# A change to a kernel

A Trainium2 kernel in raw Bass. Each change is traced through the code before it is run; then its result is given, and at the end why.

## The inputs

From the reference program:

~~~python
kernel_name = 'mk_macaron_d1_jaxref_r4_4761e6'
_drawn_inputs = setup_inputs
def setup_inputs(seed: int=0):
    np.random.seed(seed)
    _w = jnp.asarray
    def _L0_attn_setup():
        import jax, jax.numpy as jnp
        import numpy as np
        H = 256
        B_SZ = 4
        L = 512
        key = jax.random.key(seed)
        ks = jax.random.split(key, 7)
        s_in = 1.0 / np.sqrt(H)
        x = jax.random.normal(ks[0], (B_SZ, L, H), dtype=jnp.float32)
        W_proj = jax.random.uniform(ks[1], (4 * H, H), minval=-s_in, maxval=s_in, dtype=jnp.float32)
        W_delta = jax.random.uniform(ks[2], (H, H), minval=-s_in, maxval=s_in, dtype=jnp.float32)
        b_delta = jax.random.uniform(ks[3], (H,), minval=-s_in, maxval=s_in, dtype=jnp.float32)
        A = 0.02 * jax.random.normal(ks[4], (1, 1, H), dtype=jnp.float32)
        Bp = 0.02 * jax.random.normal(ks[5], (1, H, 1), dtype=jnp.float32)
        D = jnp.ones((1,), dtype=jnp.float32)
        return {'x': x, 'W_proj': W_proj, 'A': A, 'Bp': Bp, 'D': D, 'W_delta': W_delta, 'b_delta': b_delta}
    _L0_attn_in = _L0_attn_setup()
    def _L0_ffn_setup():
        import math
        import jax, jax.numpy as jnp
        import numpy as np
        CAPACITY_FACTOR = 1.25
        key = jax.random.key(seed)
        ks = jax.random.split(key, 5)
        B, S, H, F, E = (4, 1024, 256, 256, 32)
        scale_in = 1.0 / math.sqrt(H)
        scale_mid = 1.0 / math.sqrt(F)
        return {'x': jax.random.normal(ks[0], (B, S, H), dtype=jnp.float32), 'w_router': jax.random.normal(ks[1], (H, E), dtype=jnp.float32) * scale_in, 'w_gate': jax.random.normal(ks[2], (E, H, F), dtype=jnp.float32) * scale_in, 'w_up': jax.random.normal(ks[3], (E, H, F), dtype=jnp.float32) * scale_in, 'w_down': jax.random.normal(ks[4], (E, F, H), dtype=jnp.float32) * scale_mid}
    _L0_ffn_in = _L0_ffn_setup()
    _d = {'L0_attn_x': _L0_attn_in['x'], 'L0_attn_W_proj': _L0_attn_in['W_proj'], 'L0_attn_A': _L0_attn_in['A'], 'L0_attn_Bp': _L0_attn_in['Bp'], 'L0_attn_D': _L0_attn_in['D'], 'L0_attn_W_delta': _L0_attn_in['W_delta'], 'L0_attn_b_delta': _L0_attn_in['b_delta'], 'L0_ffn_w_router': _L0_ffn_in['w_router'], 'L0_ffn_w_gate': _L0_ffn_in['w_gate'], 'L0_ffn_w_up': _L0_ffn_in['w_up'], 'L0_ffn_w_down': _L0_ffn_in['w_down']}
    _x0 = _d['L0_attn_x']
    _d['L0_attn_x'] = jax.random.normal(jax.random.fold_in(jax.random.key(seed), 1), (8, 2048, 256), dtype=_x0.dtype)
    del _x0
    return _d
def setup_inputs(seed=0):
    import zlib
    import numpy as np
    out = dict(_drawn_inputs(seed))
    spreads = {}
    factors = {}
    for name, (base, spread) in spreads.items():
        noise = np.random.default_rng([zlib.crc32(name.encode()), seed]).standard_normal(out[name].shape)
        drawn = base * np.exp(spread * noise) if base else spread * noise
        out[name] = jnp.asarray(drawn.astype(out[name].dtype))
    for name, factor in factors.items():
        out[name] = (out[name] * factor).astype(out[name].dtype)
    return out
~~~

## The kernel

This version passes the check below. Parts that the changes do not touch are left out, as marked.

~~~python
from contextlib import ExitStack
import concourse.bass as bass
from concourse import mybir
ALU = mybir.AluOpType
ACT = mybir.ActivationFunctionType
AX = mybir.AxisListType.X
F32 = mybir.dt.float32
F32R = mybir.dt.float32r
BF16 = mybir.dt.bfloat16
U32 = mybir.dt.uint32
P = 128
H = 256
HC = H // P
E = 32
F = 256
BATCH, SEQ = 8, 2048
T = BATCH * SEQ
NT = T // P
TB = SEQ // P
CAP = -(-5 * T // (4 * E))
ET = CAP // P
DROP = E * CAP
CH = 2
NC = TB // CH
NU = BATCH * NC
# ... lines 26 to 29 left out
R_ID, R_A, R_B, R_G = H, H + 1, H + 2, H + 3
RW = H + 4
BIG = 3 << 20
XR = 3
# ... lines 34 to 37 left out
class Count:
    def __init__(self, sem, credit=0):
        self.sem, self.credit = sem, credit
    def at(self, n):
        assert n + self.credit >= 1
        return n + self.credit
    def grant(self, eng):
        eng.sem_inc(self.sem, self.credit)
class Links:
    def __init__(self, sem):
        self.sem, self.n = sem, 0
    def next(self):
        self.n += 1
        return self.n
def macaron(nc, x, w_proj0, w_delta_t, w_c, w_c_t, w_r_t, a_vec, b_vec, d_vec, b_delta,
            w_router, w_gate, w_up, w_down, c_f32, c_bf16, c_u32, out):
    with ExitStack() as ctx:
        names = [0]
        def sb(shape, dt=F32, stack=ctx, name="t"):
            names[0] += 1
            return stack.enter_context(nc.sbuf_tensor(f"{name}_{names[0]}", shape, dt))
        def sem(name):
            names[0] += 1
            return ctx.enter_context(nc.semaphore(f"{name}_{names[0]}"))
# ... lines 62 to 65 left out
        x1_rows = nc.dram_tensor("x1_rows", [T, H], F32, kind="Internal").ap()
        slots1 = nc.dram_tensor("slots1", [DROP, RW], F32, kind="Internal").ap()
        slots2 = nc.dram_tensor("slots2", [DROP, RW], F32, kind="Internal").ap()
        ps = ctx.enter_context(nc.psum_tensor("ps", [P, 8, 512], F32))
        NF = 128 + 32 + 8 + ET
        CF = sb([P, NF], name="cf")
        CB = sb([P, 256], BF16, name="cb")
        TOK = sb([P, NT], U32, name="tok")
# ... lines 74 to 82 left out
        REV = CF[:, 128:160]
        NHALF = CF[:, 160:168]
        PLACE = CF[:, 168:168 + ET]
        TRI = CB[:, 0:128]
        ONES = CB[:, 128:256]
        def mid(ap, n):
            return ap.unsqueeze(1).to_broadcast([P, n, ap.shape[1]])
        def last(ap, k):
            return ap.unsqueeze(2).to_broadcast([P, ap.shape[1], k])
        class Stream:
            X = sb([P, XR, TB, H], F32, name="x")
            SLOTS = 4 * XR
            loaded = [sem(f"x_in{k}") for k in range(4 * XR)]
            stored = [sem(f"x_out{k}") for k in range(4 * XR)]
            def __init__(self, turn, src, dst):
                self.first = turn * NQ4
                self.src = src.rearrange("(q j p) d -> q p j d", p=P, j=4)
                self.dst = dst.rearrange("(q j p) d -> q p j d", p=P, j=4)
# ... lines 101 to 107 left out
            def load(self, sp, q):
                use, slot = divmod(q + self.first, self.SLOTS)
                if use:
                    sp.wait_ge(self.stored[slot], 16 * use)
                sp.dma_start(self.quarter(q), self.src[q]).then_inc(self.loaded[slot], 16)
            def arrived(self, eng, q):
                use, slot = divmod(q + self.first, self.SLOTS)
                eng.wait_ge(self.loaded[slot], 16 * (use + 1))
            def store(self, sp, q, based):
                sp.wait_ge(based.sem, based.at(2 * q + 2))
                sp.dma_start(self.dst[q], self.quarter(q)).then_inc(self.stored[(q + self.first) % self.SLOTS], 16)
            def all_stored(self, sp):
                for k in range(self.SLOTS):
                    sp.wait_ge(self.stored[k], 16 * len(range(k, self.first + NQ4, self.SLOTS)))
        class Tail:
            def __init__(self, stack, tag, turn_banks, logit_banks, count_bank, groups, stream, slots):
                self.bt, self.bl, self.bc = turn_banks, logit_banks, count_bank
                self.groups, self.stream, self.slots = groups, stream, slots
                self.group_of = [g for g, (lo, hi) in enumerate(groups) for _ in range(lo, hi)]
                s = lambda shape, dt=F32, name="r": sb(shape, dt, stack, name)
                gt = CH * max(hi - lo for lo, hi in groups)
                self.bs = s([P, 2, gt, 6])
                self.mv = s([P, 2, gt, 2])
                self.rb, self.nb, self.ve, self.mn = (s([P, 2, TB]) for _ in range(4))
                self.s1, self.s2 = s([P, 2, TB]), s([P, 2, TB])
                self.xn = s([P, XR, TB, RW], F32, "xn")
                self.xt = s([P, 2, HC, CH, P])
                self.d = s([P, TB, E])
                self.cand = s([P, TB, E])
                self.oh = s([P, TB, E], BF16)
                self.small = s([P, 9, TB])
                self.slot = s([P, XR, TB], U32)
                self.carry = s([P, E], BF16)
                self.cr = s([P, E])
                self.stats_in = count(f"{tag}_bn")
                self.stats = count(f"{tag}_stats")
                self.rdone = count(f"{tag}_rstd", 2)
                self.scaled = count(f"{tag}_scaled")
                self.normed = count(f"{tag}_normed", NC + 1)
                self.based = count(f"{tag}_based", NC + 1)
                self.turned = count(f"{tag}_turned")
                self.evac = count(f"{tag}_evac", 2)
                self.logits = count(f"{tag}_logits", 2)
                self.shifted = count(f"{tag}_shifted", 2)
                self.chosen = count(f"{tag}_chosen")
                self.expd = count(f"{tag}_exp")
                self.ohd = count(f"{tag}_onehot")
                self.cnt = count(f"{tag}_count")
                self.cread = count(f"{tag}_count_read")
                self.carried = count(f"{tag}_carried")
                self.ready = count(f"{tag}_slots", 2)
                self.total = sem(f"{tag}_total")
                self.scattered = [sem(f"{tag}_scattered{k}") for k in range(XR)]
                self.pool_links = Links(sem(f"{tag}_pool"))
                self.post_links = Links(sem(f"{tag}_post"))
            def dve_setup(self, dve):
                self.shifted.grant(dve)
                self.ready.grant(dve)
                dve.memset(self.carry[:], 0.0).then_inc(self.carried.sem, 1)
            def dve_stats(self, dve, n):
                lo = self.groups[self.group_of[n]][0]
                for j in range(CH):
                    ins = dve.bn_stats(self.bs[:, self.group_of[n] % 2, CH * (n - lo) + j, :],
                                       self.stream.tile(CH * n + j))
                ins.then_inc(self.stats_in.sem, 1)
            def dve_aggr(self, dve, g):
                lo, hi = self.groups[g]
                dve.wait_ge(self.rdone.sem, self.rdone.at(g - 1))
                dve.wait_ge(self.stats_in.sem, self.stats_in.at(hi))
# ... lines 177 to 182 left out
            def pool_rstd(self, pool, g):
                lo, hi = self.groups[g]
                t, r, n = lo // NC, lo // NC % 2, CH * (hi - lo)
                k = slice(CH * lo % TB, CH * lo % TB + n)
                if lo % NC == 0:
                    pool.wait_ge(self.ready.sem, self.ready.at(t - 1))
                    pool.wait_ge(self.normed.sem, self.normed.at(NC * (t - 1)))
                    pool.wait_ge(self.based.sem, self.based.at(NC * (t - 1)))
                pool.wait_ge(self.stats.sem, self.stats.at(g + 1))
                apart(pool)
                links = self.pool_links
                nc.gpsimd.tensor_scalar(self.ve[:, r, k], self.mv[:, g % 2, 0:n, 1], EPS, None, ALU.add)
                nc.gpsimd.tensor_scalar(self.mn[:, r, k], self.mv[:, g % 2, 0:n, 0], -1.0, None,
                                        ALU.mult).then_inc(links.sem, 1)
                pool.wait_ge(links.sem, links.next())
                apart(pool)
                nc.gpsimd.tensor_tensor(self.rb[:, r, k], self.ve[:, r, k], NHALF[:, 0:n],
                                        ALU.pow).then_inc(links.sem, 1)
                pool.wait_ge(links.sem, links.next())
                apart(pool)
                nc.gpsimd.tensor_tensor(self.nb[:, r, k], self.mn[:, r, k], self.rb[:, r, k],
                                        ALU.mult).then_inc(self.rdone.sem, 1)
# ... lines 205 to 207 left out
                nc.gpsimd.tensor_scalar(self.s2[:, r, k], self.nb[:, r, k], 0.5, None,
                                        ALU.mult).then_inc(self.scaled.sem, 1)
            def pool_base(self, pool, n):
                t = n // NC
                pool.wait_ge(self.normed.sem, self.normed.at(n + 1))
                pool.wait_ge(self.scaled.sem, self.scaled.at(self.group_of[n] + 1))
                apart(pool)
                for j in range(CH):
                    k = CH * n % TB + j
                    x_t = self.stream.tile(CH * n + j)
# ... lines 218 to 225 stand in the diff
                        out=self.slots, out_offset=bass.IndirectOffsetOnAxis(ap=self.slot[:, t % XR, k:k + 1], axis=0),
                        in_=self.xn[:, t % XR, k, :], in_offset=None, bounds_check=DROP - 1, oob_is_err=False,
                    ).then_inc(self.scattered[t % XR], 16)
            def all_scattered(self, pool):
                for k in range(XR):
                    pool.wait_ge(self.scattered[k], 16 * TB * len(range(k, BATCH, XR)))
# ... lines 232 to 234 left out
            def act_norm(self, act, n):
                t = n // NC
                if n % NC == 0 and t >= XR:
                    act.wait_ge(self.scattered[t % XR], 16 * TB * (t // XR))
# ... lines 239 to 245 left out
            def act_evac(self, act, n):
                act.wait_ge(self.turned.sem, self.turned.at(n + 1))
                act.wait_ge(self.logits.sem, self.logits.at(n - 1))
                act.copy(self.xt[:, n % 2].rearrange("p a b c -> p (a b c)"),
                         ps[:, self.bt[n % len(self.bt)], :]).then_inc(self.evac.sem, 1)
            def act_base(self, act, n):
                t = n // NC
# ... lines 253 to 255 left out
                for j in range(CH):
                    k = CH * n % TB + j
                    x_t = self.stream.tile(CH * n + j)
# ... lines 259 to 267 stand in the diff
                pe.wait_ge(self.normed.sem, self.normed.at(n + 1))
                pe.wait_ge(self.evac.sem, self.evac.at(n + 1 - len(self.bt)))
                for j in range(CH):
                    for h in range(HC):
                        o = (h * CH + j) * P
                        ins = pe.transpose(ps[:, self.bt[n % len(self.bt)], o:o + P],
                                           self.xn[:, n // NC % XR, CH * n % TB + j, h * P:(h + 1) * P], IDENT)
                ins.then_inc(self.turned.sem, 1)
            def pe_logits(self, pe, n):
                t = n // NC
                pe.wait_ge(self.evac.sem, self.evac.at(n + 1))
                if n % NC == 0:
                    pe.wait_ge(self.shifted.sem, self.shifted.at(t + 1 - len(self.bl)))
                for j in range(CH):
                    k = CH * n % TB + j
                    for h in range(HC):
# ... lines 284 to 304 stand in the diff
                free = self.cand[:].rearrange("p t e -> p (t e)")[:, 0:E * ET].rearrange("p (e k) -> p e k", k=ET)
                dve.wait_ge(self.total, 1)
                dve.tensor_tensor(free, mid(PLACE, E), last(ps[:, self.bc, 0:E], ET), ALU.is_ge).then_inc(links.sem, 1)
                dve.wait_ge(links.sem, links.next())
# ... lines 309 to 349 stand in the diff
                    dve.tensor_tensor(self.carry[:], self.carry[:], self.cr[:], ALU.add).then_inc(self.carried.sem, 1)
                    dve.wait_ge(links.sem, links.next())
                    dve.scalar_tensor_tensor(t2, t1, float(DROP - 1 - BIG), acc, ALU.add, ALU.mult).then_inc(links.sem, 1)
                    dve.scalar_tensor_tensor(row[:, :, R_G], gt, 0.5, acc, ALU.mult, ALU.mult)
# ... lines 354 to 363 stand in the diff
            with ExitStack() as st:
                stream = Stream(0, x, x1_rows)
                groups = []
                for t in range(BATCH):
                    w = 2 if t in (0, BATCH - 1) else 4
                    groups += [(NC * t + lo, NC * t + lo + w) for lo in range(0, NC, w)]
                tail = Tail(st, "p1", (0, 1), (2, 3), 4, groups, stream, slots1)
                LEAD, POST, SCATTER, BASE = 4, 9, 13, 3
                s_const = sem("const_in")
                s_w = sem("w_in")
                s_prep, s_prepd = sem("prep"), sem("prep_done")
                WIN = sb([P, 6, H], F32, st, "win")
                DV = sb([P, 1], F32, st, "dv")
                WT = sb([P, 2, H], F32, st, "wt")
                block = st.enter_context(nc.Block())
                @block.sync
                def _(sp):
                    sp.dma_start(CF[:], c_f32).then_inc(s_const, 16)
                    for q in range(4):
                        stream.load(sp, q)
                    sp.dma_start(CB[:], c_bf16).then_inc(s_const, 16)
                    sp.dma_start(TOK[:], c_u32).then_inc(s_const, 16)
# ... lines 386 to 392 left out
                    for n in range(NFILL):
                        fill(sp, 0, slots1, n)
                        if n % 2 == 1 and n // 2 < 4:
                            stream.load(sp, 8 + n // 2)
                    for q in range(NQ4):
                        stream.store(sp, q, tail.based)
                        if q >= 1 and q - 1 + 4 * XR < NQ4:
                            stream.load(sp, q - 1 + 4 * XR)
                    stream.all_stored(sp)
                @block.gpsimd
                def _(pool):
# ... lines 404 to 426 stand in the diff
                            tail.act_evac(act, S - 1)
                        if 0 <= S - BASE < NU:
                            tail.act_base(act, S - BASE)
                @block.vector
# ... lines 431 to 440 stand in the diff
                                    if n % 2 == 0:
                                        stream.arrived(dve, n // 2)
                                    tail.dve_stats(dve, n)
                                tail.dve_aggr(dve, g)
                        if S == 2:
                            dve.wait_ge(s_prep, 1)
                            dve.tensor_copy(WT[:], ps[:, 5, :].rearrange("p (a b) -> p a b", a=2)).then_inc(s_prepd, 1)
                            dve.tensor_scalar(WIN[:, 4:6, :], WIN[:, 4:6, :], DV[:, 0:1], None,
                                              ALU.mult).then_inc(s_prepd, 1)
# ... lines 450 to 453 left out
                            dve.tensor_tensor(WA[:, 2:4, :], WT[:], WA[:, 0:2, :].bitcast(F32),
                                              ALU.subtract).then_inc(s_prepd, 1)
                            dve.tensor_tensor(WA[:, 6:8, :], WIN[:, 4:6, :], WA[:, 4:6, :].bitcast(F32),
                                              ALU.subtract).then_inc(s_prepd, 1)
                    tail.dve_empty(dve)
                @block.tensor
# ... lines 460 to 466 stand in the diff
                                for j in range(HC):
# ... lines 468 to 475 stand in the diff
                            tail.pe_logits(pe, S - 1)
                    tail.pe_total(pe)
        NQ = (ET + 1) // 2
# ... lines 479 to 497 left out
        def experts(turn, slots, rows):
            with ExitStack() as st:
# ... lines 500 to 513 left out
                def _(sp):
                    views = [w.rearrange("e (a p) f -> e p a f", p=P) for w in (w_gate, w_up, w_down)]
                    slot_rows = slots.rearrange("(e k p) d -> e p k d", p=P, k=ET)
                    def weights(e):
                        sp.wait_ge(wlo.sem, wlo.at(3 * e))
                        for k, v in enumerate(views):
                            sp.dma_start(WRAW[:, 2 * k:2 * k + 2, :], v[e % E]).then_inc(w_in, 16)
                    def slots_in(e):
# ... lines 522 to 525 left out
                        sp.dma_start(XG[:, e % GR], slot_rows[e % E]).then_inc(xg_in[e % GR], 16)
# ... lines 527 to 607 left out
                def _(dve):
# ... lines 609 to 611 left out
                    def split_w(e, k):
                        dve.wait_ge(whi.sem, whi.at(3 * e + k + 1))
                        w = slice(2 * k, 2 * k + 2)
                        dve.tensor_tensor(WS[:, e % 2, 1, w], WRAW[:, w], WS[:, e % 2, 0, w].bitcast(F32),
                                          ALU.subtract).then_inc(wlo.sem, 1)
                    def x_lo(e, q):
# ... lines 618 to 620 left out
                        dve.tensor_tensor(XS[:, 1, :, s], o, XS[:, 0, :, s].bitcast(F32),
                                          ALU.subtract).then_inc(xlo.sem, 1)
                    def h_lo(e, m):
# ... lines 624 to 626 left out
                        dve.tensor_tensor(HS[:, 1, f, s], HF[:, m % 2, :], HS[:, 0, f, s].bitcast(F32),
                                          ALU.subtract).then_inc(hlo.sem, 1)
# ... lines 629 to 653 left out
                    for e in range(first, end):
                        more = e + 1 < end
                        for m in range(5):
                            if m < 4:
                                dve.wait_ge(silu.sem, silu.at(4 * e + m + 1))
                                dve.wait_ge(hlo.sem, hlo.at(4 * e + m - 1))
                                dve.tensor_tensor(HF[:, m % 2, :], ps[:, 3 + 2 * (m % 2), 0:SL], SG[:, m % 2, :],
                                                  ALU.mult).then_inc(hm.sem, 1)
# ... lines 662 to 679 left out
                def _(pe):
# ... lines 681 to 702 left out
                    for e in range(first, end):
# ... lines 704 to 719 left out
                        for q in range(NQ):
# ... lines 721 to 724 left out
                            for j in range(widths[q] // P):
                                ins = product(
                                    ps[:, 6 + (NQ * e + q) % 2, j * H:(j + 1) * H],
# ... lines 728 to 731 left out
        def attention():
            with ExitStack() as st:
                BG, BX, BY, BC = 0, 1, 3, 7
                BZ = (2, 6)
                stream = Stream(1, x1_rows, out)
                groups = [(2 * q, 2 * q + 2) for q in range(NQ4)]
                tail = Tail(st, "p3", (4,), (5,), BC, groups, stream, slots2)
                s = lambda shape, dt=F32, name="a": sb(shape, dt, st, name)
                WC, WCT = s([P, HC, H]), s([P, HC, H])
                VEC = s([P, 6, HC])
                A1, B1, BD, NBD, ABD = (VEC[:, k, :] for k in range(5))
                RA, NA, VEA, MNA = (s([P, 2, TB]) for _ in range(4))
                BSA, MVA = s([P, 2, 4, 6]), s([P, 2, 4, 2])
                XA = s([P, TB, H + 1])
# ... lines 746 to 774 left out
                f_links = Links(sem("a_factors"))
                log_links = Links(sem("b_act"))
                block = st.enter_context(nc.Block())
# ... lines 778 to 784 stand in the diff
                def _(sp):
                    for q in range(4):
                        stream.load(sp, q)
                    for dst, src in ((WC, w_c), (WCT, w_c_t)):
                        sp.dma_start(dst[:], src.rearrange("(a p) e -> p a e", p=P)).then_inc(s_w, 16)
                    for k, v in enumerate((a_vec, b_vec, b_delta)):
                        sp.dma_start(VEC[:, k, :], v).then_inc(s_w, 16)
                    for q in range(4, 4 * XR):
                        stream.load(sp, q)
                    for q in range(NQ4):
                        stream.store(sp, q, tail.based)
                        if q >= 1 and q - 1 + 4 * XR < NQ4:
# ... lines 797 to 799 left out
                def _(pool):
# ... lines 801 to 803 left out
                    def a_rstd(p):
                        a, r = p // 4, p // 4 % 2
                        if p % 4 == 0:
                            pool.wait_ge(normed.sem, normed.at(NC * (a - 1)))
# ... lines 808 to 811 left out
                        nc.gpsimd.tensor_scalar(MNA[:, r, k], MVA[:, p % 2, :, 0], -1.0, None,
                                                ALU.mult).then_inc(a_links.sem, 1)
                        pool.wait_ge(a_links.sem, a_links.next())
# ... lines 815 to 817 left out
                        pool.wait_ge(a_links.sem, a_links.next())
                        apart(pool)
                        nc.gpsimd.tensor_tensor(NA[:, r, k], MNA[:, r, k], RA[:, r, k],
                                                ALU.mult).then_inc(rstd.sem, 1)
                    for S in range(FIRST, LAST + NC):
                        for n in at(S, A_STATS):
# ... lines 824 to 831 stand in the diff
                            if n % 2 == 1:
                                tail.pool_rstd(pool, n // 2)
                    tail.all_scattered(pool)
                @block.scalar
                def _(act):
# ... lines 837 to 842 left out
                    def a_norm(n):
                        a, c = n // NC, n % NC
                        if a >= 1:
                            act.wait_ge(b_turned.sem, b_turned.at(n - NC + 1))
# ... lines 847 to 853 left out
                    def x_hi(n):
                        act.wait_ge(b_turned.sem, b_turned.at(n + 1))
                        act.wait_ge(residual_done.sem, residual_done.at(n - 2))
                        act.copy(XS[:, n % 3, 0].rearrange("p a b -> p (a b)"), ps[:, BX, :]).then_inc(x_hi_done.sem, 1)
                    def softplus(n):
# ... lines 859 to 865 left out
                        act.wait_ge(log_links.sem, log_links.next())
                        act.activation(AB[:, n % 2], AB[:, n % 2], ACT.Exp, scale=-1.0).then_inc(log_links.sem, 1)
                        act.wait_ge(log_links.sem, log_links.next())
                        act.activation(AB[:, n % 2], AB[:, n % 2], ACT.Ln, bias=1.0).then_inc(log_done.sem, 1)
                    def d_a(n):
                        act.wait_ge(softplus_done.sem, softplus_done.at(n + 1))
                        act.wait_ge(residual_done.sem, residual_done.at(n - 1))
                        for h in range(HC):
                            ins = act.activation(YT[:, n % 2, h, :], AB[:, n % 2, h, :], ACT.Exp,
                                                 bias=ABD[:, h:h + 1], scale=A1[:, h:h + 1])
                        ins.then_inc(da_done.sem, 1)
                    for S in range(FIRST, LAST):
                        for n in at(S, NORM):
                            tail.act_norm(act, n)
                        for n in at(S, PLUS):
# ... lines 881 to 888 stand in the diff
                            tail.act_evac(act, n)
                        for n in at(S, A_NORM):
                            a_norm(n)
                @block.vector
                def _(dve):
# ... lines 894 to 898 left out
                    dve.tensor_scalar(NBD, BD, -1.0, None, ALU.mult).then_inc(s_set, 1)
                    dve.tensor_tensor(ABD, A1, BD, ALU.mult).then_inc(s_set, 1)
# ... lines 901 to 913 left out
                    def a_sums(a):
                        dve.wait_ge(gram_done.sem, gram_done.at(NC * a + NC))
                        dve.tensor_copy(GS[:], ps[:, BG, 0:NG]).then_inc(gram_read.sem, 1)
                    def a_factors(a):
                        dve.wait_ge(sums_done.sem, sums_done.at(a + 1))
                        dve.wait_ge(residual_done.sem, residual_done.at(NC * (a - 1)) if a >= 1 else 1)
# ... lines 920 to 929 left out
                        dve.wait_ge(f_links.sem, f_links.next())
                        dve.tensor_tensor(uv[:, 2, 1:2], uv[:, 2, 1:2], uv[:, 3, 0:1], ALU.add).then_inc(f_links.sem, 1)
                        dve.wait_ge(f_links.sem, f_links.next())
                        dve.tensor_tensor(uv[:, 0, :], uv[:, 2, :], B1, ALU.mult)
                        dve.tensor_tensor(uv[:, 1, :], sums[:, P:P + HC], B1, ALU.mult).then_inc(sums_read.sem, 1)
# ... lines 935 to 939 left out
                    def x_lo(n):
                        dve.wait_ge(x_hi_done.sem, x_hi_done.at(n + 1))
                        dve.tensor_tensor(XS[:, n % 3, 1].rearrange("p a b -> p (a b)"), ps[:, BX, :],
                                          XS[:, n % 3, 0].bitcast(F32).rearrange("p a b -> p (a b)"),
                                          ALU.subtract).then_inc(x_lo_done.sem, 1)
# ... lines 945 to 959 left out
                    def x_new(n):
                        dve.wait_ge(residual_done.sem, residual_done.at(n + 1))
                        x_t = stream.pair(n).rearrange("p a b -> p (a b)")
                        dve.tensor_tensor(x_t, x_t, ps[:, BY, :], ALU.add).then_inc(x_added.sem, 1)
                    for S in range(FIRST, LAST):
                        for n in at(S, DELTA):
                            x_lo(n)
                        for a in batches(S, 1):
                            a_sums(a)
                        for a in batches(S, 2):
# ... lines 970 to 977 stand in the diff
                        for n in at(S, PLUS):
                            scan(n)
                        for n in at(S, A_STATS):
                            if n % 2 == 0:
# ... lines 982 to 999 stand in the diff
                    tail.pe_setup(pe)
                    residual_done.grant(pe)
                    pe.wait_ge(s_w, 80)
                    def gram(n):
                        a, c = n // NC, n % NC
# ... lines 1005 to 1007 left out
                        for j in range(CH):
                            x_c = XA[:, CH * c + j, :]
                            first = c == 0 and j == 0
                            end = c == NC - 1 and j == CH - 1
                            pe.matmul(ps[:, BG, 0:H + 1], x_c[:, 0:P], x_c, start=first, stop=end,
                                      skip_group_check=True)
                            ins = pe.matmul(ps[:, BG, H + 1:NG], x_c[:, P:H], x_c[:, P:H + 1], start=False, stop=end,
                                            skip_group_check=True)
                        ins.then_inc(gram_done.sem, 1)
                    def sums(a):
                        pe.wait_ge(gram_read.sem, gram_read.at(a + 1))
                        if a >= 3:
                            pe.wait_ge(tail.cread.sem, tail.cread.at(a - 2))
# ... lines 1021 to 1045 left out
                    def residual(n):
# ... lines 1047 to 1052 left out
                        for j in range(CH):
# ... lines 1054 to 1056 left out
                            for i, src in enumerate((YT, CC)):
                                for h in range(HC):
                                    ins = pe.matmul(ps[:, BY, j * H + h * P:j * H + (h + 1) * P],
                                                    src[:, n % 2, h, j * P:(j + 1) * P], DIAG[:, t % 2, i, h, :],
                                                    start=False, stop=(i == 1 and h == HC - 1),
                                                    skip_group_check=True)
                        ins.then_inc(residual_done.sem, 1)
                    for S in range(FIRST, LAST):
# ... lines 1065 to 1068 left out
                        for a in batches(S, 1):
                            sums(a)
                        for n in at(S, DELTA):
                            delta(n)
                        for n in at(S, LOGIT):
                            tail.pe_logits(pe, n)
                        for n in at(S, NORM):
# ... lines 1076 to 1085 stand in the diff
        attention()
        experts(1, slots2, out)
_ARRAYS = ["x", "w_proj0", "w_delta_t", "w_c", "w_c_t", "w_r_t", "a_vec", "b_vec", "d_vec", "b_delta",
           "w_router", "w_gate", "w_up", "w_down", "c_f32", "c_bf16", "c_u32"]
# ... lines 1090 to 1124 left out
~~~

## The check

Each version is built for the chip and then run in the instruction-level simulator with its race detector on. The run must end, and the outputs must be finite and agree with the reference within bounds. A version can fail by a data race, a semaphore race, a deadlock, NaN or inf, wrong values, a read of memory that it has not written, or a refusal by the build. The simulator fills memory that was never written with NaN and refuses most reads of bytes that still belong to an earlier tile.

## Change 1, to the kernel above

~~~diff
--- before.py
+++ after.py
@@ -218,8 +218,9 @@
                     ins = nc.gpsimd.tensor_scalar(x_t, x_t, self.s1[:, t % 2, k:k + 1], self.s2[:, t % 2, k:k + 1],
                                                   ALU.mult, ALU.add)
                 ins.then_inc(self.based.sem, 1)
-            def pool_scatter(self, pool, t, tiles):
-                pool.wait_ge(self.ready.sem, self.ready.at(t + 1))
+            def pool_scatter(self, pool, c, tiles):
+                t = CHOICES[c][0]
+                pool.wait_ge(self.ready.sem, self.ready.at(c + 1))
                 apart(pool)
                 for k in tiles:
                     nc.gpsimd.indirect_dma_start(
@@ -259,9 +260,10 @@
                     ins = act.activation(x_t, x_t, ACT.Identity, bias=self.s2[:, t % 2, k:k + 1],
                                          scale=self.s1[:, t % 2, k:k + 1])
                 ins.then_inc(self.based.sem, 1)
-            def act_exp(self, act, t):
-                act.wait_ge(self.chosen.sem, self.chosen.at(t + 1))
-                act.activation(self.d[:], self.d[:], ACT.Exp).then_inc(self.expd.sem, 1)
+            def act_exp(self, act, c):
+                n = CHOICES[c][2] - CHOICES[c][1]
+                act.wait_ge(self.chosen.sem, self.chosen.at(c + 1))
+                act.activation(self.d[:, 0:n], self.d[:, 0:n], ACT.Exp).then_inc(self.expd.sem, 1)
             def pe_setup(self, pe):
                 self.logits.grant(pe)
             def pe_turn(self, pe, n):
@@ -284,21 +286,22 @@
                         ins = pe.matmul(ps[:, self.bl[t % len(self.bl)], k * E:(k + 1) * E],
                                         self.xt[:, n % 2, h, j, :], WR[:, h, :], start=(h == 0), stop=(h == HC - 1))
                 ins.then_inc(self.logits.sem, 1)
-            def pe_count(self, pe, t):
-                pe.wait_ge(self.ohd.sem, self.ohd.at(t + 1))
-                pe.wait_ge(self.carried.sem, self.carried.at(t + 1))
-                if t:
-                    pe.wait_ge(self.cread.sem, self.cread.at(t))
-                ct = ps[:, self.bc, :].rearrange("p (t e) -> p t e", e=E)
-                pe.matmul(ct, ONES, mid(self.carry[:], TB), start=True, stop=False, skip_group_check=True)
-                for j in range(TB - 1):
-                    pe.matmul(ct[:, j + 1:, :], ONES, mid(self.oh[:, j, :], TB - 1 - j), start=False, stop=False,
+            def pe_count(self, pe, c):
+                n = CHOICES[c][2] - CHOICES[c][1]
+                pe.wait_ge(self.ohd.sem, self.ohd.at(c + 1))
+                pe.wait_ge(self.carried.sem, self.carried.at(c + 1))
+                if c:
+                    pe.wait_ge(self.cread.sem, self.cread.at(c))
+                ct = ps[:, self.bc, 0:n * E].rearrange("p (t e) -> p t e", e=E)
+                pe.matmul(ct, ONES, mid(self.carry[:], n), start=True, stop=False, skip_group_check=True)
+                for j in range(n - 1):
+                    pe.matmul(ct[:, j + 1:, :], ONES, mid(self.oh[:, j, :], n - 1 - j), start=False, stop=False,
                               skip_group_check=True)
-                pe.matmul(ct, TRI, self.oh[:], start=False, stop=True,
+                pe.matmul(ct, TRI, self.oh[:, 0:n], start=False, stop=True,
                           skip_group_check=True).then_inc(self.cnt.sem, 1)
             def pe_total(self, pe):
-                pe.wait_ge(self.carried.sem, self.carried.at(BATCH + 1))
-                pe.wait_ge(self.cread.sem, self.cread.at(BATCH))
+                pe.wait_ge(self.carried.sem, self.carried.at(len(CHOICES) + 1))
+                pe.wait_ge(self.cread.sem, self.cread.at(len(CHOICES)))
                 pe.matmul(ps[:, self.bc, 0:E], ONES, self.carry[:], start=True, stop=True).then_inc(self.total, 1)
             def dve_empty(self, dve):
                 links = self.post_links
@@ -309,41 +312,44 @@
                 dve.tensor_scalar(free, free, float(BIG), None, ALU.mult).then_inc(links.sem, 1)
                 dve.wait_ge(links.sem, links.next())
                 dve.tensor_copy(EMPTY[:], free)
-            def post(self, dve, t, step):
+            def post(self, dve, c, step):
+                t, lo, hi = CHOICES[c]
+                n, tiles = hi - lo, slice(lo, hi)
+                d, cand, oh = self.d[:, 0:n], self.cand[:, 0:n], self.oh[:, 0:n]
                 links, s = self.post_links, self.small
-                lg = ps[:, self.bl[t % len(self.bl)], :].rearrange("p (t e) -> p t e", e=E)
-                ct = ps[:, self.bc, :].rearrange("p (t e) -> p t e", e=E)
-                mx, rr, se, gt, ci, acc, t1, t2, std = (s[:, k, :] for k in range(9))
-                row = self.xn[:, t % XR]
+                lg = ps[:, self.bl[t % len(self.bl)], :].rearrange("p (t e) -> p t e", e=E)[:, tiles]
+                ct = ps[:, self.bc, 0:n * E].rearrange("p (t e) -> p t e", e=E)
+                mx, rr, se, gt, ci, acc, t1, t2, std = (s[:, k, 0:n] for k in range(9))
+                row = self.xn[:, t % XR, tiles]
                 if step == 0:
-                    dve.wait_ge(self.logits.sem, self.logits.at(NC * t + NC))
+                    dve.wait_ge(self.logits.sem, self.logits.at(NC * t + hi // CH))
                     dve.reduce_max(mx, lg, AX).then_inc(links.sem, 1)
                     dve.wait_ge(links.sem, links.next())
-                    dve.tensor_tensor(self.d[:], lg, last(mx, E), ALU.subtract).then_inc(self.shifted.sem, 1)
+                    dve.tensor_tensor(d, lg, last(mx, E), ALU.subtract).then_inc(self.shifted.sem, 1)
                 if step == 1:
-                    dve.wait_ge(self.shifted.sem, self.shifted.at(t + 1))
-                    dve.scalar_tensor_tensor(self.cand[:], self.d[:], 0.0, mid(REV, TB), ALU.is_ge,
+                    dve.wait_ge(self.shifted.sem, self.shifted.at(c + 1))
+                    dve.scalar_tensor_tensor(cand, d, 0.0, mid(REV, n), ALU.is_ge,
                                              ALU.mult).then_inc(self.chosen.sem, 1)
-                    dve.wait_ge(self.chosen.sem, self.chosen.at(t + 1))
-                    dve.reduce_max(rr, self.cand[:], AX).then_inc(links.sem, 1)
+                    dve.wait_ge(self.chosen.sem, self.chosen.at(c + 1))
+                    dve.reduce_max(rr, cand, AX).then_inc(links.sem, 1)
                     dve.wait_ge(links.sem, links.next())
-                    dve.tensor_tensor(self.oh[:], mid(REV, TB), last(rr, E), ALU.is_equal).then_inc(self.ohd.sem, 1)
+                    dve.tensor_tensor(oh, mid(REV, n), last(rr, E), ALU.is_equal).then_inc(self.ohd.sem, 1)
                 if step == 2:
-                    dve.tensor_tensor(std, self.ve[:, t % 2, :], self.rb[:, t % 2, :], ALU.mult)
-                    dve.tensor_scalar(row[:, :, R_B], self.mn[:, t % 2, :], -1.0, None, ALU.mult)
-                    dve.tensor_copy(row[:, :, R_ID].bitcast(U32), TOK[:, TB * t:TB * t + TB])
-                    dve.wait_ge(self.expd.sem, self.expd.at(t + 1))
-                    dve.reduce_sum(se, self.d[:], AX).then_inc(links.sem, 1)
+                    dve.tensor_tensor(std, self.ve[:, t % 2, tiles], self.rb[:, t % 2, tiles], ALU.mult)
+                    dve.tensor_scalar(row[:, :, R_B], self.mn[:, t % 2, tiles], -1.0, None, ALU.mult)
+                    dve.tensor_copy(row[:, :, R_ID].bitcast(U32), TOK[:, TB * t + lo:TB * t + hi])
+                    dve.wait_ge(self.expd.sem, self.expd.at(c + 1))
+                    dve.reduce_sum(se, d, AX).then_inc(links.sem, 1)
                     dve.wait_ge(links.sem, links.next())
                     dve.tensor_scalar(row[:, :, R_A], std, 0.5, None, ALU.add)
                     dve.reciprocal(gt, se).then_inc(links.sem, 1)
                     dve.wait_ge(links.sem, links.next())
                 if step == 3:
-                    dve.wait_ge(self.cnt.sem, self.cnt.at(t + 1))
-                    dve.tensor_tensor(self.cand[:], self.oh[:], ct, ALU.mult).then_inc(self.cread.sem, 1)
-                    dve.wait_ge(self.cread.sem, self.cread.at(t + 1))
-                    dve.reduce_sum(ci, self.cand[:], AX)
-                    dve.reduce_sum(self.cr[:], self.oh[:].rearrange("p t e -> p e t"), AX).then_inc(links.sem, 1)
+                    dve.wait_ge(self.cnt.sem, self.cnt.at(c + 1))
+                    dve.tensor_tensor(cand, oh, ct, ALU.mult).then_inc(self.cread.sem, 1)
+                    dve.wait_ge(self.cread.sem, self.cread.at(c + 1))
+                    dve.reduce_sum(ci, cand, AX)
+                    dve.reduce_sum(self.cr[:], oh.rearrange("p t e -> p e t"), AX).then_inc(links.sem, 1)
                     dve.wait_ge(links.sem, links.next())
                     dve.tensor_scalar(acc, ci, float(CAP), None, ALU.is_le)
                     dve.scalar_tensor_tensor(t1, rr, float(-CAP), ci, ALU.mult, ALU.add).then_inc(links.sem, 1)
@@ -354,10 +360,14 @@
                     dve.wait_ge(links.sem, links.next())
                     dve.tensor_scalar(t1, t2, float(BIG), None, ALU.add).then_inc(links.sem, 1)
                     dve.wait_ge(links.sem, links.next())
-                    dve.tensor_copy(self.slot[:, t % XR, :], t1).then_inc(self.ready.sem, 1)
+                    dve.tensor_copy(self.slot[:, t % XR, tiles], t1).then_inc(self.ready.sem, 1)
         def fill(sp, k, slots, n):
             rows = slots.rearrange("(n p k) d -> n p (k d)", p=P, k=FR)
             sp.dma_start(rows[n], ZERO[:]).then_inc(filled[k], 16)
+        CHOICES = [(t, 0, TB) for t in range(BATCH - 1)] + [(BATCH - 1, 0, TB // 2), (BATCH - 1, TB // 2, TB)]
+        def choices(S, at):
+            return [c for c, (t, lo, hi) in enumerate(CHOICES)
+                    if NC * t + hi // CH - NC + at + (2 if lo else 0) == S]
         def batches(S, at):
             return [t for t in range(BATCH) if NC * t + at == S]
         def route():
@@ -404,23 +414,24 @@
                     tail.pool_setup(pool)
                     nc.gpsimd.memset(ZERO[:], 0.0).then_inc(zeroed, 1)
                     pool.wait_ge(s_const, 64)
-                    for S in range(-LEAD, NU + SCATTER):
+                    for S in range(-LEAD, NU + SCATTER + 2):
                         for g, (lo, hi) in enumerate(groups):
                             if lo - LEAD == S:
                                 tail.pool_rstd(pool, g)
                         if S == SCATTER:
                             pool.wait_ge(filled[0], 16 * NFILL)
                         for u in range(NC):
-                            for t in batches(S, SCATTER + u):
-                                tail.pool_scatter(pool, t, (2 * u, 2 * u + 1))
+                            for c in choices(S, SCATTER + u):
+                                if CHOICES[c][1] <= 2 * u < CHOICES[c][2]:
+                                    tail.pool_scatter(pool, c, (2 * u, 2 * u + 1))
                     tail.all_scattered(pool)
                 @block.scalar
                 def _(act):
                     tail.act_setup(act)
                     tail.based.grant(act)
-                    for S in range(NU + 12):
-                        for t in batches(S, POST + 2):
-                            tail.act_exp(act, t)
+                    for S in range(NU + 14):
+                        for c in choices(S, POST + 2):
+                            tail.act_exp(act, c)
                         if S < NU:
                             tail.act_norm(act, S)
                         if 0 <= S - 1 < NU:
@@ -431,10 +442,10 @@
                 def _(dve):
                     dve.wait_ge(s_const, 64)
                     tail.dve_setup(dve)
-                    for S in range(-LEAD, NU + 13):
+                    for S in range(-LEAD, NU + 15):
                         for q in range(4):
-                            for t in batches(S, POST + q):
-                                tail.post(dve, t, q)
+                            for c in choices(S, POST + q):
+                                tail.post(dve, c, q)
                         for g, (lo, hi) in enumerate(groups):
                             if lo - LEAD == S:
                                 for n in range(lo, hi):
@@ -460,7 +471,7 @@
                 def _(pe):
                     pe.wait_ge(s_const, 64)
                     tail.pe_setup(pe)
-                    for S in range(NU + 12):
+                    for S in range(NU + 14):
                         if S == 4:
                             pe.wait_ge(s_w, 64)
                             for kh in range(HC):
@@ -468,8 +479,8 @@
                                     ins = pe.matmul(ps[:, 5, kh * H:(kh + 1) * H], WIN[:, j, kh * P:(kh + 1) * P],
                                                     WIN[:, 2 + j, :], start=(j == 0), stop=(j == HC - 1))
                             ins.then_inc(s_prep, 1)
-                        for t in batches(S, POST + 2):
-                            tail.pe_count(pe, t)
+                        for c in choices(S, POST + 2):
+                            tail.pe_count(pe, c)
                         if S < NU:
                             tail.pe_turn(pe, S)
                         if 0 <= S - 1 < NU:
@@ -778,7 +789,7 @@
                 TURN, DELTA, PLUS, RES, NORM, LOGIT = 0, 1, 2, 3, 6, 7
                 A_STATS, A_NORM, GRAM = -10, -8, -7
                 POST_AT, COUNT_AT, SCATTER_AT, BASE_AT = (14, 15, 16, 19), 18, 20, 7
-                FIRST, LAST = A_STATS, NU + 20
+                FIRST, LAST = A_STATS, NU + 22
                 def at(S, lag):
                     return [S - lag] if 0 <= S - lag < NU else []
                 @block.sync
@@ -824,8 +835,9 @@
                             if n % 2 == 0:
                                 a_rstd(n // 2)
                         for u in range(NC):
-                            for t in batches(S, SCATTER_AT + u):
-                                tail.pool_scatter(pool, t, (2 * u, 2 * u + 1))
+                            for c in choices(S, SCATTER_AT + u):
+                                if CHOICES[c][1] <= 2 * u < CHOICES[c][2]:
+                                    tail.pool_scatter(pool, c, (2 * u, 2 * u + 1))
                         for n in at(S, BASE_AT):
                             tail.pool_base(pool, n)
                         for n in at(S, RES + 1):
@@ -881,8 +893,8 @@
                             d_a(n)
                         for n in at(S, TURN):
                             x_hi(n)
-                        for t in batches(S, POST_AT[1] + 1):
-                            tail.act_exp(act, t)
+                        for c in choices(S, POST_AT[1] + 1):
+                            tail.act_exp(act, c)
                         for n in at(S, DELTA):
                             softplus(n)
                         for n in at(S, NORM):
@@ -970,8 +982,8 @@
                             a_factors(a)
                         for n in at(S, PLUS):
                             softplus(n)
-                        for t in batches(S, POST_AT[1]):
-                            tail.post(dve, t, 1)
+                        for c in choices(S, POST_AT[1]):
+                            tail.post(dve, c, 1)
                         for n in at(S, A_STATS):
                             if n % 2 == 0:
                                 a_stats(n // 2)
@@ -982,18 +994,18 @@
                                 a_aggr(n // 2)
                         for n in at(S, RES):
                             x_new(n)
-                        for t in batches(S, POST_AT[2]):
-                            tail.post(dve, t, 2)
-                        for t in batches(S, POST_AT[3]):
-                            tail.post(dve, t, 3)
+                        for c in choices(S, POST_AT[2]):
+                            tail.post(dve, c, 2)
+                        for c in choices(S, POST_AT[3]):
+                            tail.post(dve, c, 3)
                         for n in at(S, RES):
                             dve.wait_ge(x_added.sem, x_added.at(n + 1))
                             apart(dve)
                             tail.dve_stats(dve, n)
                             if n % 2 == 1:
                                 tail.dve_aggr(dve, n // 2)
-                        for t in batches(S, POST_AT[0]):
-                            tail.post(dve, t, 0)
+                        for c in choices(S, POST_AT[0]):
+                            tail.post(dve, c, 0)
                     tail.dve_empty(dve)
                 @block.tensor
                 def _(pe):
@@ -1076,10 +1088,11 @@
                             tail.pe_turn(pe, n)
                         for n in at(S, GRAM):
                             gram(n)
-                        for t in batches(S, COUNT_AT):
+                        for c in choices(S, COUNT_AT):
+                            t = CHOICES[c][0]
                             if t + 2 < BATCH:
                                 pe.wait_ge(sums_read.sem, sums_read.at(t + 3))
-                            tail.pe_count(pe, t)
+                            tail.pe_count(pe, c)
                     tail.pe_total(pe)
         route()
         experts(0, slots1, x1_rows)
~~~

### Trace

1. Hunks in order.
- `pool_scatter`, `act_exp`, `pe_count`, `pe_total`: index by choice c; `ready`, `chosen`, `ohd`, `carried`, `cread` count choices; `d`, `oh` and count bank `bc` are cut to n tiles.
- `post`: slices `d`, `cand`, `oh`, `small`, `slot`, `xn`, `ve`, `rb`, `mn`; step 0 waits for fewer logits.
- `CHOICES`, `choices`: seven whole batches, then batch 7 as tiles 0-8 and 8-16.
- route loops: longer ranges, `choices` in place of `batches`, on Pool, ACT, DVE, PE.
- attention: `LAST` becomes NU + 22; the same replacement on Pool, ACT, DVE, PE.

2. Constants: TB = 16, NC = 8, NU = 64. `CHOICES` has 9 entries. `choices(S, at)` gives c = t for t ≤ 6 at S = 8t + at. For c7: 56 + 4 - 8 + at = 52 + at. For c8: 56 + 8 - 8 + at + 2 = 58 + at. c6 is at 48 + at, so c7 follows c6 by 4 steps where the old spacing was 8.

3. Do the scatters cover each tile once? In route, c0 runs u = 0..7 at S = 13..20. c6 runs at S = 61..68. c7 has S = 65 + u; the test `CHOICES[c][1] <= 2 * u < CHOICES[c][2]` keeps u = 0..3, S = 65..68. c8 keeps u = 4..7, S = 75..78. The loop ends at 78. Batch 7 posts 16 increments on `scattered[1]` as before, so `all_scattered` is met. In attention c8 scatters at 82..85 and LAST - 1 = 85. Closed.

4. Do the counts still name the right batch? `pool_rstd` waits `ready.at(t - 1)`, at t = 7 six increments, choices 0..5, whole batches. `pe_logits` in route uses `shifted.at(t + 1 - 2)`, again choices 0..5 at t = 7. In attention, with one logits bank, it is `shifted.at(7)`, choices 0..6. `pe_total` asks for `carried` 10: the setup's one plus nine posts, and `cread` 9. These agree.

5. Operands. `ct` at n = 8 is 256 columns of bank `bc`. The moving operand `mid(self.oh[:, j, :], n - 1 - j)` at j = 0 is 7 × 32 columns, matching `ct[:, 1:, :]`. TRI covers 256 columns against `self.oh[:, 0:n]`. For c8, `oh[:, 0:8]` stands for tiles 8..15, consistently in post and count. `self.carry` is bf16 with one addition more. `CHOICES` is bound in the enclosing function before any method runs. All legal.

6. Does step 0 of c7 share its logits bank with PE? Post waits `self.logits.at(NC * t + hi // CH)` = logits of n = 0..59. In route it reads bank `bl[7 % 2]` = 3, columns 0..255, at DVE S = 61. PE at S = 61 issues `pe_logits(60)` into bank 3, columns 256..319. That call waits for `evac.at(61)`, and for `shifted` only when `n % NC == 0`; 60 % 8 is 4. The evac of 60 waits for `turned` and for logits 0..58 in the printed lines. The ACT wait on c7 (`chosen.at(8)`, S = 63) comes before evac(62) but after evac(60) and evac(61). So logits(60) and logits(61) are not ordered against the DVE read of the same bank. In the old code the read began only after all eight logits calls of the batch, and the next use of that bank waited on `shifted`. The Trainium skill's PSUM page says two engines on one bank and quadrant collide even at disjoint columns. Some norm lines are left out, but the printed ones give no order.

7. Attention interleaving. `POST_AT` = (14, 15, 16, 19).
- c6: step 0 at S = 62, step 1 at 63, step 2 at 64, step 3 at 67; count at 66.
- c7: step 0 at 66, step 1 at 67, step 2 at 68, step 3 at 71; count at 70.
- c8: 72, 73, 74, 77; count at 76.
For the old code, t + 1 step 1 was at 8t + 23, after t step 3 at 8t + 19. Now c7 step 1 and c6 step 3 both fall at S = 67.

8. Which comes first inside S = 67 on DVE? The loop has `choices(S, POST_AT[1])` before `choices(S, POST_AT[3])`. So c7 step 1 writes `cand`, `rr` and `oh[:, 0:8]` first. Then c6 step 3 runs `dve.tensor_tensor(cand, oh, ct, ALU.mult)` with `oh` tiles 0..7 belonging to batch 7, and `t1` from `rr` whose first 8 entries are batch 7's. Ranks and slots of eight tiles of batch 6, and `carry`, become wrong.

9. Is the write to `oh` ordered against PE's count of c6? PE at S = 66 reads `self.oh[:, j, :]` for j = 0..14 and all of `oh` through TRI. DVE's c7 step 1 waits `shifted.at(8)`, `chosen.at(8)` and a link, all raised by DVE. The last printed PE waits before it are c7 step 0's logits 0..59, where logits(59) is PE S = 66 (LOGIT = 7) and is issued before `pe_count` in that S, and residual(63) of S = 66, whose position in the PE loop also precedes the count. The wait `self.cnt.at(7)` that protects `oh` sits in c6 step 3, after the overwrite. So PE's reads and DVE's write of `oh` have no order between them.

10. Route repeated: c6 steps at 57..60, c7 at 61..64, c8 at 67..70, so no overlap of scratch there. `act_exp` on c7 in attention is at S = 68, after c6's `d` was summed at 64. `pe_count` c7 at 70 waits for c6's carry from 67. No cycle of waits appears.

11. Forecast. At least two unordered pairs stand: the logits bank, met already in route, and `oh` in attention between DVE write and PE read. The overwritten `oh` and `rr` also give wrong slots on every schedule, but the race detector meets the unordered accesses before outputs are compared. No line closes either pair. A data race is expected.

Verdict before the run: it fails with a data race (chance of passing: 4 in 100).

### Result

The version failed with a data race.

~~~text
PsumBankConflict: PSUM bank conflict (core 0): PE WRITE(ps) and the earlier DVE READ(ps) both use PSUM bank 3, partitions 0-31, and nothing orders them: the earlier instruction is DVE instruction #412 and engine PE is only synchronized with DVE instructions through #386.
Prior Instruction I-2437 : DVE TensorTensor wait:S[p1_post_100]>=57 out=[dt.float32@r_71_set:[[512, 128], [1, 256]]] in=[dt.float32@ps_set+1536:[[4096, 128], [1, 256]], dt.float32@r_74_set:[[144, 128], [1, 8], [0, 32]]] op=AluOpType.subtract  update:S[p1_shifted_87]++1
Current Instruction I-3339 :  PE Matmult wait:S[p1_evac_85]>=63 out=[dt.float32@ps_set+1792:[[4096, 128], [1, 32]]] in=[dt.float32@wr_7_set:[[64, 128], [1, 32]], dt.float32@r_70_set:[[1024, 128], [1, 128]]] start_tensor_calc=True stop_tensor_calc=False tile_size=(128, 128) tile_position=(0, 0) 
~~~

## Trying a fix

Step 6 found it: I-2437 is c7's step 0 reading bank 3; I-3339, waiting for evac 63 (61 plus credit 2), is `pe_logits(60)` at column 256. `pe_logits` lacks a `shifted` wait at unit 60. Steps 8 and 9 name the second fault, mended too by reordering DVE.

~~~diff
--- before.py
+++ after.py
@@ -281,4 +281,7 @@
                 if n % NC == 0:
                     pe.wait_ge(self.shifted.sem, self.shifted.at(t + 1 - len(self.bl)))
+                for c, (b, lo, hi) in enumerate(CHOICES):
+                    if lo and n == NC * b + lo // CH:
+                        pe.wait_ge(self.shifted.sem, self.shifted.at(c))
                 for j in range(CH):
                     k = CH * n % TB + j
@@ -983,6 +986,4 @@
                         for n in at(S, PLUS):
                             softplus(n)
-                        for c in choices(S, POST_AT[1]):
-                            tail.post(dve, c, 1)
                         for n in at(S, A_STATS):
                             if n % 2 == 0:
@@ -999,4 +1000,6 @@
                         for c in choices(S, POST_AT[3]):
                             tail.post(dve, c, 3)
+                        for c in choices(S, POST_AT[1]):
+                            tail.post(dve, c, 1)
                         for n in at(S, RES):
                             dve.wait_ge(x_added.sem, x_added.at(n + 1))
~~~

Unit 60 now waits for `shifted.at(8)`, raised by c7's read, which needs only logits 0..59, so no cycle forms. In attention at S = 67, c6's step 3 waits for `cnt.at(7)` and finishes with `oh` and `rr` before c7's step 1 writes them. ACT's exponent comes one step later, so the move should not block it. The remaining risk is a batch-counted wait in a left-out line. Chance of passing: 85 in 100.

The patched version passed the check.

The run confirms that the patched version passes; it was not run on a chip. The patch cures both faults: the new wait falls only at unit 60, in route and attention alike, and the DVE move puts c7's step 1 behind c6's step 3. It gives up the overlap of c7's read with `pe_logits(60)`. Shifting c7 by one step in `choices` was another place for the second fault. The move alone was not run.

## Why change 1 failed

The deciding rule, given by the message and the Trainium skill's PSUM page, goes by bank and quadrant, so disjoint columns do not help. In the original kernel the read waited for all eight logits calls of the batch, and the bank's next use waited on `shifted`.

For the second fault the rule is that scratch shared by choices may be rewritten only after its last reader. Before the change the spacing of eight steps ensured this.

A chip would be harmed whenever the accesses overlap. The PSUM page reports a collision error and wrong data for the reader.

The trace in hindsight. The forecast was right. Step 6 decided it. The skipped `shifted` wait comes from the code; the message says only that nothing orders the pair. By the printed lines, attention's bank 5 had the same open pair, which the same wait closes; no run shows it.

Steps 8 and 9 name the second fault, in attention, and the printed code bears them out. No message shows it, since the first fault stopped the run and the patched version mends both at once.

To carry over. When a batch is split so that its first part is consumed early, check whether the producer still writes the second part into the same PSUM bank, and whether its wait on the reader fires at the new boundary. Also recompute, in every phase, whether the closer spacing lets one part's early step overtake the previous part's last step on shared scratch.
